# A change to a kernel

A Trainium2 kernel in Tile for eight cores. Each change is traced through the code before it is run; then its result is given, and at the end why.

## The inputs

From the reference program:

~~~python
kernel_name = 'mk_adj_preln_d1_adj_r2_1c4a02'
_drawn_inputs = setup_float32
def setup_float32(seed: int=0):
    np.random.seed(seed)
    _w = jnp.asarray
    def _rec_inputs():
        import jax
        import jax.numpy as jnp
        _gk = jax.random.key(0)
        x = 7.22e-05 + 1 * jax.random.normal(jax.random.fold_in(_gk, 1), (16, 512, 512), jnp.float32)
        _a = jax.random.bernoulli(jax.random.fold_in(_gk, 2), 0.03125, (16, 512, 512))
        _a = jnp.logical_or(_a, jnp.swapaxes(_a, -1, -2))
        _a = jnp.logical_or(_a, jnp.eye(512, dtype=bool))
        _af = _a.astype(jnp.float32)
        _af = _af * jax.random.uniform(jax.random.fold_in(_gk, 3), (16, 512, 512), jnp.float32, 0.05, 4.42607)
        adj = _af
        return (x, adj)
    x, adj = _rec_inputs()
    def _L0_gnn_setup():
        import jax, jax.numpy as jnp
        import numpy as np
        NUM_HEADS = 16
        key = jax.random.key(0)
        ks = jax.random.split(key, 7)
        B, N, D = (16, 256, 512)
        return {'x': jax.random.normal(ks[0], (B, N, D), dtype=jnp.float32), 'spatial_encoding': jax.random.normal(ks[1], (B, N, N), dtype=jnp.float32), 'edge_encoding': jax.random.normal(ks[2], (B, N, N), dtype=jnp.float32), 'Wq': jax.random.normal(ks[3], (D, D), dtype=jnp.float32) * D ** (-0.5), 'Wk': jax.random.normal(ks[4], (D, D), dtype=jnp.float32) * D ** (-0.5), 'Wv': jax.random.normal(ks[5], (D, D), dtype=jnp.float32) * D ** (-0.5), 'Wo': jax.random.normal(ks[6], (D, D), dtype=jnp.float32) * D ** (-0.5)}
    _L0_gnn_all = _L0_gnn_setup()
    _L0_gnn_in = {k: v for k, v in _L0_gnn_all.items() if k in ('Wq', 'Wk', 'Wv', 'Wo')}
    del _L0_gnn_all
    return {'x': x, 'adj': adj, 'L0_gnn_Wq': _L0_gnn_in['Wq'], 'L0_gnn_Wk': _L0_gnn_in['Wk'], 'L0_gnn_Wv': _L0_gnn_in['Wv'], 'L0_gnn_Wo': _L0_gnn_in['Wo']}
def setup_float32(seed=0):
    import zlib
    import numpy as np
    out = dict(_drawn_inputs(seed))
    spreads = {}
    factors = {'L0_gnn_Wq': 3.249, 'L0_gnn_Wk': 3.203}
    for name, (base, spread) in spreads.items():
        noise = np.random.default_rng([zlib.crc32(name.encode()), seed]).standard_normal(out[name].shape)
        drawn = base * np.exp(spread * noise) if base else spread * noise
        out[name] = jnp.asarray(drawn.astype(out[name].dtype))
    for name, factor in factors.items():
        out[name] = (out[name] * factor).astype(out[name].dtype)
    return out
def setup_inputs():
    return {k: jnp.asarray(v).astype(jnp.bfloat16) for k, v in setup_float32(0).items()}
~~~

## The kernel

This version passes the check below.

~~~python
import concourse.bass as bass
import concourse.mybir as mybir
import concourse.tile as tile
from concourse.libnrt import (
    PhysicalAddress,
    get_dma_mask_from_physical,
    logical_to_physical_core_id,
)
BF = mybir.dt.bfloat16
F32 = mybir.dt.float32
AF = mybir.ActivationFunctionType
ALU = mybir.AluOpType
ENG = mybir.EngineType
NB = 2
N = 512
D = 512
T = 4
G = 4
HPG = 4
HD = 32
SCALE = float(D) ** -0.5
EPS = 1e-5
SCHEDULE = [
    "D ls 0 0", "D ls 0 1", "D ls 0 2", "P wt q 0", "P wt k 0", "D wtE q 0", "D wtE k 0",
    "D ls 0 3", "D la 0 0", "P at 0 2", "D la 0 1", "P at 0 3", "A atE 0 2", "A atE 0 3",
    "D la 0 2", "P ht 0 1", "D htE 0 1", "P wt q 1", "D wtE q 1", "P at 0 0", "D la 0 3",
    "A atE 0 0", "P ht 0 2", "D htE 0 2", "P wt k 1", "P ht 0 3", "D wtE k 1", "D htE 0 3",
    "P at 0 1", "P ht 0 0", "A atE 0 1", "D htE 0 0", "P wt v 0", "P k 0 0", "D wtE v 0", "P q 0 1",
    "D kE 0 0", "P q 0 0", "D qE 0 1", "P k 0 1", "D qE 0 0", "D ls 1 0", "P S 0", "A kE 0 1",
    "P S 1", "D ls 1 1", "A exp 0", "P wt v 1", "P wt v 3", "D wtE v 1", "D wtE v 3", "P wt v 2",
    "D ls 1 2", "A exp 1", "P wt k 2", "P S 2", "D wtE v 2", "D wtE k 2", "P v 0 1", "A exp 2",
    "D bias 0", "P S 3", "P k 0 2", "D vE 0 1", "A exp 3", "D bias 1", "P S 4", "P v 0 2",
    "A exp 4", "D kE 0 2", "P S 5", "D vE 0 2", "P wt q 2", "A exp 5", "P S 6", "D wtE q 2",
    "D bias 2", "P v 0 3", "A exp 6", "P q 0 2", "D vE 0 3", "D bias 3", "P S 7", "A qE 0 2",
    "P v 0 0", "A exp 7", "D bias 4", "P S 8", "P wt q 3", "A exp 8", "D vE 0 0", "P S 9",
    "D wtE q 3", "P pv 0 0 0 4 0 2", "D bias 5", "A exp 9", "P S 10", "D pvE 0 0 0 4 0 2",
    "P pv 0 0 0 4 2 2", "A exp 10", "D bias 6", "P S 11", "P wt k 3", "A exp 11",
    "D pvE 0 0 0 4 2 2", "P S 12", "D wtE k 3", "P ot 0 0 0 4", "D bias 7", "P q 0 3", "A exp 12",
    "P S 13", "D otE 0 0 0 4", "D qE 0 3", "P pv 0 1 0 4 2 2", "A exp 13", "D bias 8", "P S 14",
    "P pv 0 1 0 4 0 2", "A exp 14", "D pvE 0 1 0 4 2 2", "P S 15", "D pvE 0 1 0 4 0 2", "P wt o 1",
    "A exp 15", "D wtE o 1", "P ot 0 1 0 4", "D bias 9", "P at 1 3", "A atE 1 3", "D otE 0 1 0 4",
    "D bias 10", "P at 1 0", "P at 1 2", "A atE 1 0", "A atE 1 2", "D bias 11", "P at 1 1",
    "A atE 1 1", "P k 0 3", "D ls 1 3", "P pv 0 2 0 4 0 2", "A kE 0 3", "D la 1 0", "D la 1 1",
    "P S 16", "D pvE 0 2 0 4 0 2", "P S 17", "A exp 16", "P ht 1 0", "D la 1 2", "P ht 1 1",
    "D htE 1 0", "D htE 1 1", "P ht 1 2", "D la 1 3", "A exp 17", "P pv 0 2 0 4 2 2", "D htE 1 2",
    "P S 18", "D pvE 0 2 0 4 2 2", "P ht 1 3", "A exp 18", "P S 19", "D htE 1 3", "P ot 0 2 0 4",
    "D bias 12", "P q 1 0", "A exp 19", "P S 20", "D otE 0 2 0 4", "D qE 1 0", "P k 1 0",
    "A exp 20", "D bias 13", "P q 1 1", "D kE 1 0", "A qE 1 1", "D bias 14", "P S 21", "P S 22",
    "A exp 21", "P wt o 0", "P k 1 1", "D wtE o 0", "A exp 22", "P wt o 2", "D kE 1 1", "P S 23",
    "D wtE o 2", "P wt o 3", "D bias 15", "P q 1 2", "A exp 23", "P S 24", "D wtE o 3", "D qE 1 2",
    "P pv 0 3 0 4 2 2", "A exp 24", "D bias 16", "P S 25", "P k 1 3", "A exp 25",
    "D pvE 0 3 0 4 2 2", "D kE 1 3", "P k 1 2", "D bias 17", "P q 1 3", "A kE 1 2", "D bias 18",
    "P S 26", "A qE 1 3", "P S 27", "A exp 26", "P pv 0 3 0 4 0 2", "P v 1 1", "D pvE 0 3 0 4 0 2",
    "A exp 27", "P S 28", "D vE 1 1", "P ot 0 3 0 4", "A exp 28", "D otE 0 3 0 4", "P S 29",
    "D bias 19", "P v 1 3", "A exp 29", "P op 0 2", "D vE 1 3", "D bias 20", "P S 30", "P op 0 0",
    "A exp 30", "D opE 0 2", "P S 31", "D opE 0 0", "P op 0 1", "A exp 31", "D bias 21", "P S 32",
    "P v 1 0", "A exp 32", "D opE 0 1", "D bias 22", "P S 33", "P v 1 2", "A vE 1 0", "D bias 23",
    "P S 34", "A vE 1 2", "P op 0 3", "P pv 1 2 0 2 0 4", "D opE 0 3", "X ex 0", "P pv 1 0 0 2 0 4",
    "D pvE 1 2 0 2 0 4", "P pv 1 1 0 2 0 4", "A exp 33", "D pvE 1 0 0 2 0 4", "P ot 1 2 0 2",
    "D pvE 1 1 0 2 0 4", "A exp 34", "P S 35", "D otE 1 2 0 2", "D bias 24", "P ot 1 1 0 2",
    "P pv 1 3 0 2 0 4", "A exp 35", "P S 36", "D otE 1 1 0 2", "D pvE 1 3 0 2 0 4",
    "P pv 1 0 2 1 0 4", "A exp 36", "D pvE 1 0 2 1 0 4", "P ot 1 3 0 2", "P S 37", "D otE 1 3 0 2",
    "P ot 1 0 2 1", "D bias 25", "P ot 1 0 0 2", "A exp 37", "P S 38", "D otE 1 0 2 1",
    "D otE 1 0 0 2", "P pv 1 1 2 1 0 4", "D bias 26", "A exp 38", "P op 1 1", "D pvE 1 1 2 1 0 4",
    "P S 39", "D opE 1 1", "P ot 1 1 2 1", "P S 40", "A exp 39", "D otE 1 1 2 1", "D bias 27",
    "P pv 1 2 2 1 0 4", "P op 1 0", "A exp 40", "D pvE 1 2 2 1 0 4", "P S 41", "D opE 1 0",
    "X ex 1", "P ot 1 2 2 1", "A exp 41", "D otE 1 2 2 1", "P S 42", "D bias 28",
    "P pv 1 3 2 1 0 4", "D pvE 1 3 2 1 0 4", "A exp 42", "P pv 1 0 3 1 0 4", "D bias 29",
    "P ot 1 3 2 1", "D pvE 1 0 3 1 0 4", "D otE 1 3 2 1", "D bias 30", "P pv 1 1 3 1 0 4",
    "P ot 1 0 3 1", "D pvE 1 1 3 1 0 4", "D otE 1 0 3 1", "D bias 31", "P pv 1 2 3 1 0 4",
    "P op 1 2", "D pvE 1 2 3 1 0 4", "D opE 1 2", "X ex 2", "P pv 1 3 3 1 0 4", "P ot 1 2 3 1",
    "D pvE 1 3 3 1 0 4", "D otE 1 2 3 1", "P ot 1 3 3 1", "P ot 1 1 3 1", "D otE 1 3 3 1",
    "D otE 1 1 3 1", "P op 1 3", "D opE 1 3", "X ex 3",
]
def input_shard_spec():
    ax = ("core_a", "core_b", "hbm")
    return {"x": (ax, None, None), "adj": (ax, None, None)}
def kernel(tc, ins, outs):
    nc = tc.nc
    out = outs[0]
    x, adj = ins["x"], ins["adj"]
    wins = {k: ins["L0_gnn_W" + k] for k in "qkvo"}
    with (
        tc.sbuf_pool(name="const", bufs=1) as cp,
        tc.sbuf_pool(name="work", bufs=2) as wp,
        tc.psum_pool(name="ps", bufs=3) as ps,
    ):
        ident = cp.tile([128, 128], BF, name="ident")
        nc.gpsimd.memset(ident[:], 1.0)
        nc.gpsimd.affine_select(
            out=ident[:], in_=ident[:], compare_op=ALU.is_equal, fill=0.0,
            base=0, pattern=[[-1, 128]], channel_multiplier=1,
        )
        epsn = cp.tile([128, 1], F32, name="epsn")
        nc.gpsimd.memset(epsn[:], -0.5)
        chunks = [(0, 0, 4), (1, 0, 2), (1, 2, 1), (1, 3, 1)]
        recv = [cp.tile([128, 7, L * D], BF, name=f"recv{i}") for i, (_, _, L) in enumerate(chunks)]
        xs = [cp.tile([128, T, D], BF, name=f"xs{b}") for b in range(NB)]
        an = [cp.tile([128, T, N], BF, name=f"an{b}") for b in range(NB)]
        wn = {k: cp.tile([128, 4, D], BF, name=f"wn_{k}", tag="wn", bufs=3) for k in "qkvo"}
        wt = {k: cp.tile([128, 4, D], BF, name=f"wt_{k}") for k in "qkvo"}
        def load_x(b, ts, eng):
            eng.dma_start(
                out=xs[b][:, ts, :], in_=x[b].rearrange("(p t) d -> p t d", t=T)[:, ts, :]
            )
        def load_w(k, cs, eng):
            eng.dma_start(
                out=wn[k][:, cs, :], in_=wins[k].rearrange("(c p) d -> p c d", p=128)[:, cs, :]
            )
        def load_adj(b, eng):
            eng.dma_start(out=an[b][:], in_=adj[b].rearrange("(p t) m -> p t m", t=T))
        load_x(0, slice(0, 1), nc.sync)
        load_x(0, slice(1, 2), nc.scalar)
        load_x(0, slice(2, 3), nc.sync)
        load_x(0, slice(3, 4), nc.scalar)
        load_w("q", slice(0, 1), nc.sync)
        load_w("k", slice(0, 1), nc.scalar)
        load_adj(0, nc.sync)
        load_w("q", slice(1, 4), nc.sync)
        load_w("k", slice(1, 4), nc.sync)
        load_w("v", slice(0, 4), nc.sync)
        load_x(1, slice(0, 4), nc.sync)
        load_adj(1, nc.sync)
        load_w("o", slice(0, 4), nc.sync)
        va = [cp.tile([128, T, 16, HD + 1], BF, name=f"va{b}") for b in range(NB)]
        for b in range(NB):
            nc.gpsimd.memset(va[b][:, :, :, HD:HD + 1], 1.0)
        hT = [cp.tile([128, 4, N], BF, name=f"hT{b}", tag="hy", bufs=3) for b in range(NB)]
        ET = [cp.tile([128, T, N], BF, name=f"ET{b}") for b in range(NB)]
        qT = [[cp.tile([128, N], BF, name=f"qT{b}{g}") for g in range(G)] for b in range(NB)]
        kT = [[cp.tile([128, N], BF, name=f"kT{b}{g}") for g in range(G)] for b in range(NB)]
        osb = [cp.tile([128, T, D], BF, name=f"osb{b}") for b in range(NB)]
        oT = [[cp.tile([128, N], BF, name=f"oT{b}{g}") for g in range(G)] for b in range(NB)]
        ysb = [cp.tile([128, T, D], BF, name=f"y{b}", tag="hy", bufs=3) for b in range(NB)]
        def m_tile(dt=F32):
            return ps.tile([128, 2048 // mybir.dt.size(dt)], dt, name="m", tag="m", bufs=2)
        held = {}
        def transpose_n(srcs):
            pt = m_tile(BF)
            for i, s in enumerate(srcs):
                nc.tensor.transpose(pt[:, i * 128:(i + 1) * 128], s, ident[:])
            n = len(srcs)
            return pt[:, :n * 128].rearrange("p (a b) -> p a b", a=n)
        def evac(eng, dst, src, scale=None):
            if eng == "A":
                if scale is None:
                    nc.scalar.copy(dst, src)
                else:
                    nc.scalar.mul(dst, src, scale)
            elif scale is None:
                nc.vector.tensor_copy(dst, src)
            else:
                nc.vector.tensor_scalar(dst, src, scale, None, ALU.mult)
        def wt_pe(k, eb):
            return transpose_n([wn[k][:, eb, dk * 128:(dk + 1) * 128] for dk in range(4)])
        def wt_ev(eng, pt, k, eb):
            evac(eng, wt[k][:, :, eb * 128:(eb + 1) * 128], pt)
        xh, st, mv, ve, rs = {}, {}, {}, {}, {}
        def ln_stats(b, t):
            if t == 0:
                xh[b] = wp.tile([128, T, D], BF, name="xh", tag="xh", bufs=1)
                st[b] = wp.tile([128, T, 6], F32, name="st")
                mv[b] = wp.tile([128, T, 2], F32, name="mv")
                ve[b] = wp.tile([128, T], F32, name="ve")
                rs[b] = wp.tile([128, T], F32, name="rs")
            nc.vector.bn_stats(st[b][:, t, :], xs[b][:, t, :])
            nc.vector.bn_aggr(mv[b][:, t, :], st[b][:, t, :])
            if t % 2 == 1:
                h = slice(t - 1, t + 1)
                nc.vector.tensor_scalar(ve[b][:, h], mv[b][:, h, 1], EPS, None, ALU.add)
                nc.gpsimd.tensor_tensor(
                    rs[b][:, h], ve[b][:, h], epsn[:].to_broadcast([128, 2]), ALU.pow
                )
        def ln_apply(b, t):
            nc.vector.tensor_scalar(
                xh[b][:, t, :], xs[b][:, t, :], mv[b][:, t, 0:1], rs[b][:, t:t + 1],
                ALU.subtract, ALU.mult,
            )
        def ht_pe(b, t):
            return transpose_n([xh[b][:, t, dk * 128:(dk + 1) * 128] for dk in range(4)])
        def ht_ev(eng, pt, b, t):
            dst = hT[b][:, :, t * 128:(t + 1) * 128]
            if eng == "A":
                nc.scalar.activation(dst, pt, AF.Relu)
            else:
                nc.vector.tensor_scalar(dst, pt, 0.0, None, ALU.max)
        def at_pe(b, t):
            cols = an[b][:].rearrange("p t (q u) -> p t u q", u=T)
            return transpose_n([cols[:, tt, t, :] for tt in range(T)])
        def at_ev(eng, pt, b, t):
            nc.scalar.activation(
                ET[b][:, t, :].rearrange("p (a c) -> p a c", a=4), pt, AF.Exp, scale=2.0
            )
        def proj(k, b, g):
            pm = m_tile()
            for dk in range(4):
                nc.tensor.matmul(
                    pm[:], lhsT=wt[k][:, dk, g * 128:(g + 1) * 128], rhs=hT[b][:, dk, :],
                    start=dk == 0, stop=dk == 3,
                )
            return pm
        def q_ev(eng, pm, b, g):
            evac(eng, qT[b][g][:], pm[:], SCALE)
        def k_ev(eng, pm, b, g):
            evac(eng, kT[b][g][:], pm[:])
        def v_pe(b, t):
            pm = m_tile()
            for dk in range(4):
                nc.tensor.matmul(
                    pm[:], lhsT=hT[b][:, dk, t * 128:(t + 1) * 128], rhs=wt["v"][:, dk, :],
                    start=dk == 0, stop=dk == 3,
                )
            return pm
        def v_ev(eng, pm, b, t):
            evac(eng, va[b][:, t, :, :HD], pm[:].rearrange("p (h d) -> p h d", d=HD))
        NV = 32
        RING = 9
        ring = cp.tile([128, 4 * RING, 512], BF, name="ring")
        visits = [(0, g, 0, 4, u) for g in range(G) for u in range(4)]
        visits += [(1, g, t0, L, u) for t0, L in ((0, 2), (2, 1), (3, 1)) for g in range(G)
                   for u in range(L)]
        slot = {}
        for i, v in enumerate(visits):
            slot[v] = (i % RING) * 4
        def scores(k):
            S = ps.tile([128, 3, 512], F32, name="S", tag="S", bufs=2)
            units = range(3 * k, min(3 * k + 3, 4 * NV))
            for i in range(4):
                for n, un in enumerate(units):
                    b, g, t0, L, u = visits[un // 4]
                    h4, W = un % 4, 128 * L
                    per = 512 // W
                    if i >= per:
                        continue
                    mt = u * per + i
                    r = slice(h4 * HD, (h4 + 1) * HD)
                    nc.tensor.matmul(
                        S[:, n, i * W:(i + 1) * W],
                        lhsT=kT[b][g][r, mt * 128:(mt + 1) * 128],
                        rhs=qT[b][g][r, t0 * 128:t0 * 128 + W],
                        start=True, stop=True, tile_position=(h4 * HD, 0),
                    )
            return S
        def expo(S, k):
            s0, n = (3 * k) % (4 * RING), min(3, 4 * NV - 3 * k)
            nc.scalar.activation(ring[:, s0:s0 + n, :], S[:, :n, :], AF.Exp)
        def bias(i):
            b, g, t0, L, u = visits[i]
            W = 128 * L
            per = 512 // W
            s0 = slot[b, g, t0, L, u]
            P = ring[:, s0:s0 + 4, :].rearrange("p h (i w) -> p h i w", w=W)
            e = ET[b][:, u * per:(u + 1) * per, t0 * 128:t0 * 128 + W]
            nc.vector.tensor_tensor(
                P, P, e.unsqueeze(1).to_broadcast([128, HPG, per, W]), ALU.mult
            )
        def pv_pe(b, g, t0, L, h0, nh):
            per = 4 // L
            om = m_tile()
            ov = om[:, :L * nh * (HD + 1)].rearrange("p (l j c) -> p l j c", l=L, j=nh)
            for l in range(L):
                for j in range(nh):
                    for mt in range(T):
                        s0 = slot[b, g, t0, L, mt // per] + h0 + j
                        w0 = (mt % per) * 128 * L + l * 128
                        nc.tensor.matmul(
                            ov[:, l, j, :],
                            lhsT=ring[:, s0, w0:w0 + 128],
                            rhs=va[b][:, mt, g * HPG + h0 + j, :],
                            start=mt == 0, stop=mt == T - 1,
                        )
            return ov
        def pv_ev(eng, ov, b, g, t0, L, h0, nh):
            rec = wp.tile([128, L, nh, 1], F32, name="rec", tag="rec", bufs=4)
            c0 = (g * HPG + h0) * HD
            nc.vector.reciprocal(rec[:], ov[:, :, :, HD:HD + 1])
            nc.vector.tensor_tensor(
                osb[b][:, t0:t0 + L, c0:c0 + nh * HD].rearrange("p l (j c) -> p l j c", j=nh),
                ov[:, :, :, :HD], rec[:].to_broadcast([128, L, nh, HD]), ALU.mult,
            )
        def ot_pe(b, g, t0, L):
            return transpose_n([osb[b][:, t0 + l, g * 128:(g + 1) * 128] for l in range(L)])
        def ot_ev(eng, pt, b, g, t0, L):
            nc.vector.tensor_copy(
                oT[b][g][:, t0 * 128:(t0 + L) * 128].rearrange("p (a c) -> p a c", a=L), pt
            )
        def op_pe(b, t):
            pm = m_tile()
            for g in range(G):
                nc.tensor.matmul(
                    pm[:], lhsT=oT[b][g][:, t * 128:(t + 1) * 128], rhs=wt["o"][:, g, :],
                    start=g == 0, stop=g == G - 1,
                )
            return pm
        def op_ev(eng, pm, b, t):
            nc.vector.tensor_tensor(ysb[b][:, t, :], pm[:], xs[b][:, t, :], ALU.add)
        with tc.collective(
            replica_groups=[list(range(8))], shared_outs=[r[:] for r in recv], sems=len(chunks)
        ) as cc:
            def exchange(ci):
                b, t0, L = chunks[ci]
                mine = ysb[b][:, t0:t0 + L, :].rearrange("p t d -> p (t d)")
                for arm in tc.SwitchCoreId([ENG.Pool, ENG.SP], n=128):
                    lead = arm.logical - arm.logical % 8
                    root = logical_to_physical_core_id(lead, arm.node_id_4)
                    if arm.logical == lead:
                        total = 0
                        for r in range(1, 8):
                            other = logical_to_physical_core_id(lead + r, arm.node_id_4)
                            total += bin(get_dma_mask_from_physical(other, root)).count("1")
                        rows = out.rearrange("(r b) (p t) d -> r b p t d", b=NB, t=T)
                        nc.sync.dma_start(
                            out=rows[0, b, :, t0:t0 + L, :], in_=ysb[b][:, t0:t0 + L, :]
                        )
                        if ci == 0:
                            cc.wait_entry_barrier(synchronizes=[])
                        cc.wait_inc(cc.sems[ci], total, acquire=[recv[ci][:]])
                        for r in range(1, 8):
                            nc.sync.dma_start(
                                out=rows[r, b, :, t0:t0 + L, :],
                                in_=recv[ci][:, r - 1, :].rearrange("p (t d) -> p t d", t=L),
                            )
                    else:
                        pa = PhysicalAddress.from_phys(root, node_id=arm.node_id_4)
                        cc.remote_dma(
                            recv[ci][:, arm.logical - lead - 1, :], mine,
                            remote_sem=cc.sems[ci], pid=pa.pnc, routing_id=pa.rid,
                            dma_engine_mask=get_dma_mask_from_physical(int(arm) % 128, root),
                        )
            starts = {
                "wt": wt_pe, "at": at_pe, "ht": ht_pe, "v": v_pe, "pv": pv_pe, "ot": ot_pe,
                "op": op_pe, "S": scores,
                "q": lambda b, g: proj("q", b, g), "k": lambda b, g: proj("k", b, g),
            }
            ends = {
                "wt": wt_ev, "at": at_ev, "ht": ht_ev, "v": v_ev, "pv": pv_ev, "ot": ot_ev,
                "op": op_ev, "q": q_ev, "k": k_ev,
            }
            others = {"ls": ln_stats, "la": ln_apply, "bias": bias, "ex": exchange}
            with tc.manual_schedule(engines={ENG.PE, ENG.DVE, ENG.Activation}):
                warm = m_tile()
                for _ in range(40):
                    nc.tensor.matmul(warm[:, :128], lhsT=ident[:], rhs=ident[:], start=True, stop=True)
                for step in SCHEDULE:
                    eng, name, *args = step.split()
                    args = tuple(int(a) if a.isdigit() else a for a in args)
                    if name == "exp":
                        expo(held.pop(("S",) + args), *args)
                    elif name in starts:
                        held[(name,) + args] = starts[name](*args)
                    elif name in others:
                        others[name](*args)
                    else:
                        ends[name[:-1]](eng, held.pop((name[:-1],) + args), *args)
~~~

## The check

Each version is built for the chip and then run in the instruction-level simulator with its race detector on. The run must end, and the outputs must be finite and agree with the reference within bounds. A version can fail by a data race, a semaphore race, a deadlock, NaN or inf, wrong values, a read of memory that it has not written, or a refusal by the build. The simulator fills memory that was never written with NaN and refuses most reads of bytes that still belong to an earlier tile. Tile gives a tile its slot at its first write; tiles of one tag take their slots in the order in which the code first writes them, while other ready work may be reordered; a deadlock over slots is found when the kernel is built. The race detector takes semaphore waits and drains, with what follows from them, as order. Queue order serves between TensorE's matmuls and transposes, except in the row-tile case below; on another engine it does not order a compute instruction's write after an earlier compute instruction's read, whatever the distance. It also counts as data races, when nothing orders them, two engines on one PSUM bank and 32-partition quadrant, reads included; two matmuls from different row tiles of one tiling mode into one bank and quadrant; and two Pool instructions in which different Q7 cores both read or both write the same 16 partitions, the cores being counted from each operand's start partition. A wait on an engine's compute instruction covers its earlier compute instructions. Most reads of SBUF or PSUM bytes last written under another tensor's name are refused, padding included.

## Change 1, to the kernel above

~~~diff
--- before.py
+++ after.py
@@ -11,6 +11,7 @@
 AF = mybir.ActivationFunctionType
 ALU = mybir.AluOpType
 ENG = mybir.EngineType
+GUARD_ENGINES = [ENG.PE, ENG.Activation, ENG.DVE]
 NB = 2
 N = 512
 D = 512
@@ -20,57 +21,65 @@
 HD = 32
 SCALE = float(D) ** -0.5
 EPS = 1e-5
+NORM2 = 768.0
+SUM_LO, SUM_HI = 2.4787522e-3, 2.3538527e17
 SCHEDULE = [
-    "D ls 0 0", "D ls 0 1", "D ls 0 2", "P wt q 0", "P wt k 0", "D wtE q 0", "D wtE k 0",
-    "D ls 0 3", "D la 0 0", "P at 0 2", "D la 0 1", "P at 0 3", "A atE 0 2", "A atE 0 3",
-    "D la 0 2", "P ht 0 1", "D htE 0 1", "P wt q 1", "D wtE q 1", "P at 0 0", "D la 0 3",
-    "A atE 0 0", "P ht 0 2", "D htE 0 2", "P wt k 1", "P ht 0 3", "D wtE k 1", "D htE 0 3",
-    "P at 0 1", "P ht 0 0", "A atE 0 1", "D htE 0 0", "P wt v 0", "P k 0 0", "D wtE v 0", "P q 0 1",
-    "D kE 0 0", "P q 0 0", "D qE 0 1", "P k 0 1", "D qE 0 0", "D ls 1 0", "P S 0", "A kE 0 1",
-    "P S 1", "D ls 1 1", "A exp 0", "P wt v 1", "P wt v 3", "D wtE v 1", "D wtE v 3", "P wt v 2",
-    "D ls 1 2", "A exp 1", "P wt k 2", "P S 2", "D wtE v 2", "D wtE k 2", "P v 0 1", "A exp 2",
-    "D bias 0", "P S 3", "P k 0 2", "D vE 0 1", "A exp 3", "D bias 1", "P S 4", "P v 0 2",
-    "A exp 4", "D kE 0 2", "P S 5", "D vE 0 2", "P wt q 2", "A exp 5", "P S 6", "D wtE q 2",
-    "D bias 2", "P v 0 3", "A exp 6", "P q 0 2", "D vE 0 3", "D bias 3", "P S 7", "A qE 0 2",
-    "P v 0 0", "A exp 7", "D bias 4", "P S 8", "P wt q 3", "A exp 8", "D vE 0 0", "P S 9",
-    "D wtE q 3", "P pv 0 0 0 4 0 2", "D bias 5", "A exp 9", "P S 10", "D pvE 0 0 0 4 0 2",
-    "P pv 0 0 0 4 2 2", "A exp 10", "D bias 6", "P S 11", "P wt k 3", "A exp 11",
-    "D pvE 0 0 0 4 2 2", "P S 12", "D wtE k 3", "P ot 0 0 0 4", "D bias 7", "P q 0 3", "A exp 12",
-    "P S 13", "D otE 0 0 0 4", "D qE 0 3", "P pv 0 1 0 4 2 2", "A exp 13", "D bias 8", "P S 14",
-    "P pv 0 1 0 4 0 2", "A exp 14", "D pvE 0 1 0 4 2 2", "P S 15", "D pvE 0 1 0 4 0 2", "P wt o 1",
-    "A exp 15", "D wtE o 1", "P ot 0 1 0 4", "D bias 9", "P at 1 3", "A atE 1 3", "D otE 0 1 0 4",
-    "D bias 10", "P at 1 0", "P at 1 2", "A atE 1 0", "A atE 1 2", "D bias 11", "P at 1 1",
-    "A atE 1 1", "P k 0 3", "D ls 1 3", "P pv 0 2 0 4 0 2", "A kE 0 3", "D la 1 0", "D la 1 1",
-    "P S 16", "D pvE 0 2 0 4 0 2", "P S 17", "A exp 16", "P ht 1 0", "D la 1 2", "P ht 1 1",
-    "D htE 1 0", "D htE 1 1", "P ht 1 2", "D la 1 3", "A exp 17", "P pv 0 2 0 4 2 2", "D htE 1 2",
-    "P S 18", "D pvE 0 2 0 4 2 2", "P ht 1 3", "A exp 18", "P S 19", "D htE 1 3", "P ot 0 2 0 4",
-    "D bias 12", "P q 1 0", "A exp 19", "P S 20", "D otE 0 2 0 4", "D qE 1 0", "P k 1 0",
-    "A exp 20", "D bias 13", "P q 1 1", "D kE 1 0", "A qE 1 1", "D bias 14", "P S 21", "P S 22",
-    "A exp 21", "P wt o 0", "P k 1 1", "D wtE o 0", "A exp 22", "P wt o 2", "D kE 1 1", "P S 23",
-    "D wtE o 2", "P wt o 3", "D bias 15", "P q 1 2", "A exp 23", "P S 24", "D wtE o 3", "D qE 1 2",
-    "P pv 0 3 0 4 2 2", "A exp 24", "D bias 16", "P S 25", "P k 1 3", "A exp 25",
-    "D pvE 0 3 0 4 2 2", "D kE 1 3", "P k 1 2", "D bias 17", "P q 1 3", "A kE 1 2", "D bias 18",
-    "P S 26", "A qE 1 3", "P S 27", "A exp 26", "P pv 0 3 0 4 0 2", "P v 1 1", "D pvE 0 3 0 4 0 2",
-    "A exp 27", "P S 28", "D vE 1 1", "P ot 0 3 0 4", "A exp 28", "D otE 0 3 0 4", "P S 29",
-    "D bias 19", "P v 1 3", "A exp 29", "P op 0 2", "D vE 1 3", "D bias 20", "P S 30", "P op 0 0",
-    "A exp 30", "D opE 0 2", "P S 31", "D opE 0 0", "P op 0 1", "A exp 31", "D bias 21", "P S 32",
-    "P v 1 0", "A exp 32", "D opE 0 1", "D bias 22", "P S 33", "P v 1 2", "A vE 1 0", "D bias 23",
-    "P S 34", "A vE 1 2", "P op 0 3", "P pv 1 2 0 2 0 4", "D opE 0 3", "X ex 0", "P pv 1 0 0 2 0 4",
-    "D pvE 1 2 0 2 0 4", "P pv 1 1 0 2 0 4", "A exp 33", "D pvE 1 0 0 2 0 4", "P ot 1 2 0 2",
-    "D pvE 1 1 0 2 0 4", "A exp 34", "P S 35", "D otE 1 2 0 2", "D bias 24", "P ot 1 1 0 2",
-    "P pv 1 3 0 2 0 4", "A exp 35", "P S 36", "D otE 1 1 0 2", "D pvE 1 3 0 2 0 4",
-    "P pv 1 0 2 1 0 4", "A exp 36", "D pvE 1 0 2 1 0 4", "P ot 1 3 0 2", "P S 37", "D otE 1 3 0 2",
-    "P ot 1 0 2 1", "D bias 25", "P ot 1 0 0 2", "A exp 37", "P S 38", "D otE 1 0 2 1",
-    "D otE 1 0 0 2", "P pv 1 1 2 1 0 4", "D bias 26", "A exp 38", "P op 1 1", "D pvE 1 1 2 1 0 4",
-    "P S 39", "D opE 1 1", "P ot 1 1 2 1", "P S 40", "A exp 39", "D otE 1 1 2 1", "D bias 27",
-    "P pv 1 2 2 1 0 4", "P op 1 0", "A exp 40", "D pvE 1 2 2 1 0 4", "P S 41", "D opE 1 0",
-    "X ex 1", "P ot 1 2 2 1", "A exp 41", "D otE 1 2 2 1", "P S 42", "D bias 28",
-    "P pv 1 3 2 1 0 4", "D pvE 1 3 2 1 0 4", "A exp 42", "P pv 1 0 3 1 0 4", "D bias 29",
-    "P ot 1 3 2 1", "D pvE 1 0 3 1 0 4", "D otE 1 3 2 1", "D bias 30", "P pv 1 1 3 1 0 4",
-    "P ot 1 0 3 1", "D pvE 1 1 3 1 0 4", "D otE 1 0 3 1", "D bias 31", "P pv 1 2 3 1 0 4",
-    "P op 1 2", "D pvE 1 2 3 1 0 4", "D opE 1 2", "X ex 2", "P pv 1 3 3 1 0 4", "P ot 1 2 3 1",
-    "D pvE 1 3 3 1 0 4", "D otE 1 2 3 1", "P ot 1 3 3 1", "P ot 1 1 3 1", "D otE 1 3 3 1",
-    "D otE 1 1 3 1", "P op 1 3", "D opE 1 3", "X ex 3",
+    "D st 0 0", "D st 0 1", "D ag 0 0", "D ag 0 1", "D ve 0 0", "D st 0 2", "P wt q 0", "P wt k 0",
+    "A wtE q 0", "D st 0 3", "D wtE k 0", "D ag 0 2", "D ag 0 3", "D ve 0 1", "D la 0 0",
+    "P at 0 0", "P at 0 3", "D la 0 1", "A atE 0 0", "D la 0 2", "A atE 0 3", "P ht 0 0",
+    "D la 0 3", "D htE 0 0", "P wt q 1", "D wtE q 1", "P wt q 3", "D wtE q 3", "P wt k 3",
+    "D wtE k 3", "P wt k 1", "D wtE k 1", "P ht 0 2", "D htE 0 2", "P ht 0 3", "D htE 0 3",
+    "P wt v 3", "D wtE v 3", "P wt v 0", "D wtE v 0", "P at 0 1", "D st 1 0", "A atE 0 1",
+    "P wt v 1", "D wtE v 1", "P at 0 2", "D st 1 1", "P ht 0 1", "A atE 0 2", "D htE 0 1",
+    "P at 1 0", "D ag 1 0", "D ag 1 1", "P k 0 1", "D ve 1 0", "A atE 1 0", "D st 1 2", "P k 0 0",
+    "D kE 0 1", "D st 1 3", "P wt o 2", "A kE 0 0", "D wtE o 2", "D ag 1 2", "P at 1 3", "D ag 1 3",
+    "P q 0 0", "D ve 1 1", "A atE 1 3", "D la 1 0", "D la 1 1", "P k 0 3", "D qE 0 0", "P S 0",
+    "D sq 0 0", "A kE 0 3", "P S 1", "A exp 0", "D la 1 2", "P ht 1 1", "P rw 0", "D htE 1 1",
+    "D rwE 0", "P ht 1 2", "D la 1 3", "A exp 1", "P wt k 2", "D htE 1 2", "P S 2", "D wtE k 2",
+    "P ht 1 3", "P wt v 2", "D htE 1 3", "A exp 2", "P S 3", "D wtE v 2", "D bias 0", "P q 0 1",
+    "A exp 3", "P v 1 2", "D qE 0 1", "D bias 1", "P S 4", "A vE 1 2", "P v 0 0", "A exp 4",
+    "D bias 2", "P S 5", "P v 1 3", "A exp 5", "D vE 0 0", "P S 6", "D vE 1 3", "P wt q 2",
+    "A exp 6", "D wtE q 2", "P wt o 3", "D bias 3", "P S 7", "P q 0 2", "A exp 7", "D wtE o 3",
+    "P S 8", "D qE 0 2", "P k 0 2", "D bias 4", "A exp 8", "P S 9", "P q 0 3", "D kE 0 2",
+    "A exp 9", "D bias 5", "P S 10", "P v 0 2", "A exp 10", "D qE 0 3", "P S 11", "D vE 0 2",
+    "P v 0 3", "D bias 6", "A exp 11", "P S 12", "P v 0 1", "D bias 7", "A vE 0 3", "P S 13",
+    "A vE 0 1", "P at 1 2", "D bias 8", "P pv 0 0 0 4 2 2", "A atE 1 2", "P pv 0 1 0 4 2 2",
+    "D pvE 0 0 0 4 2 2", "P pv 0 0 0 4 0 2", "D pvE 0 1 0 4 2 2", "D sq 0 1", "P pv 0 1 0 4 0 2",
+    "A exp 12", "D pvE 0 0 0 4 0 2", "D pvE 0 1 0 4 0 2", "P ot 0 0 0 4", "A exp 13", "P S 14",
+    "D otE 0 0 0 4", "P nm 0 1", "P wt o 0", "D nmE 0 1", "D wtE o 0", "P ht 1 0", "A exp 14",
+    "P S 15", "D htE 1 0", "P v 1 1", "D bias 9", "A exp 15", "P S 16", "D vE 1 1", "P q 1 1",
+    "D bias 10", "A exp 16", "P S 17", "P k 1 0", "D qE 1 1", "A exp 17", "P S 18", "D kE 1 0",
+    "P q 1 0", "D bias 11", "A exp 18", "P S 19", "P q 1 2", "D qE 1 0", "A exp 19", "P S 20",
+    "D qE 1 2", "P pv 0 2 0 4 0 2", "D bias 12", "A exp 20", "P S 21", "P q 1 3",
+    "D pvE 0 2 0 4 0 2", "A exp 21", "D bias 13", "P S 22", "P v 1 0", "D bias 14", "A qE 1 3",
+    "P S 23", "A vE 1 0", "P k 1 3", "D bias 15", "P pv 0 2 0 4 2 2", "A kE 1 3",
+    "P pv 0 3 0 4 2 2", "A exp 22", "D pvE 0 2 0 4 2 2", "P k 1 2", "D pvE 0 3 0 4 2 2", "A exp 23",
+    "P nm 0 0", "D kE 1 2", "D nmE 0 0", "D sq 0 2", "P ot 0 2 0 4", "P at 1 1", "D otE 0 2 0 4",
+    "A atE 1 1", "D sq 0 3", "P nm 0 2", "P rw 1", "D nmE 0 2", "A sq 1 0", "P nm 0 3", "D rwE 1",
+    "D nmE 0 3", "P wt o 1", "D bias 16", "P pv 0 3 0 4 0 2", "X hint", "A wtE o 1", "P k 1 1",
+    "D pvE 0 3 0 4 0 2", "D bias 17", "P ot 0 3 0 4", "A kE 1 1", "A otE 0 3 0 4", "P S 24",
+    "A sq 1 1", "P S 25", "P nm 1 0", "A exp 24", "D nmE 1 0", "P nm 1 1", "D sq 1 2",
+    "P pv 1 0 0 2 0 4", "D nmE 1 1", "D sq 1 3", "A exp 25", "P nm 1 2", "D pvE 1 0 0 2 0 4",
+    "P S 26", "D nmE 1 2", "P nm 1 3", "A exp 26", "P ot 0 1 0 4", "D nmE 1 3", "P S 27",
+    "D otE 0 1 0 4", "P fl", "P ot 1 0 0 2", "D flE", "A exp 27", "P S 28", "D otE 1 0 0 2",
+    "D bias 18", "X G", "P S 29", "P op 0 1", "A exp 28", "D bias 19", "P op 0 0", "A exp 29",
+    "D opE 0 1", "P S 30", "D opE 0 0", "X ex 0", "P pv 1 1 0 2 0 4", "A exp 30", "D bias 20",
+    "P S 31", "P op 0 2", "D pvE 1 1 0 2 0 4", "A exp 31", "D bias 21", "P S 32", "P ot 1 1 0 2",
+    "A opE 0 2", "P S 33", "D otE 1 1 0 2", "A exp 32", "D bias 22", "P pv 1 2 0 2 0 4", "P op 0 3",
+    "D pvE 1 2 0 2 0 4", "A exp 33", "D bias 23", "P S 34", "A opE 0 3", "X ex 1", "P ot 1 2 0 2",
+    "P S 35", "D otE 1 2 0 2", "A exp 34", "D bias 24", "P pv 1 3 0 2 0 4", "D pvE 1 3 0 2 0 4",
+    "A exp 35", "P pv 1 0 2 1 0 4", "P S 36", "D pvE 1 0 2 1 0 4", "P ot 1 3 0 2", "A exp 36",
+    "D otE 1 3 0 2", "P S 37", "D bias 25", "P op 1 1", "A exp 37", "D bias 26", "P S 38",
+    "P op 1 0", "D opE 1 1", "A exp 38", "D bias 27", "P S 39", "P pv 1 2 2 1 0 4", "A opE 1 0",
+    "X ex 2", "P S 40", "A exp 39", "D pvE 1 2 2 1 0 4", "P pv 1 3 2 1 0 4", "D bias 28",
+    "P pv 1 1 2 1 0 4", "A exp 40", "P S 41", "D pvE 1 3 2 1 0 4", "D pvE 1 1 2 1 0 4",
+    "P pv 1 0 3 1 0 4", "A exp 41", "P S 42", "D pvE 1 0 3 1 0 4", "P ot 1 1 2 1", "D otE 1 1 2 1",
+    "P ot 1 2 2 1", "A exp 42", "P ot 1 0 2 1", "D otE 1 2 2 1", "D bias 29", "P ot 1 3 2 1",
+    "A otE 1 0 2 1", "A otE 1 3 2 1", "P ot 1 0 3 1", "D bias 30", "A otE 1 0 3 1", "P op 1 2",
+    "D bias 31", "P pv 1 2 3 1 0 4", "A opE 1 2", "X ex 3", "P pv 1 1 3 1 0 4", "D pvE 1 2 3 1 0 4",
+    "D pvE 1 1 3 1 0 4", "P pv 1 3 3 1 0 4", "P ot 1 1 3 1", "D pvE 1 3 3 1 0 4", "A otE 1 1 3 1",
+    "P ot 1 3 3 1", "P ot 1 2 3 1", "A otE 1 3 3 1", "D otE 1 2 3 1", "P op 1 3", "A opE 1 3",
+    "X ex 4",
 ]
 def input_shard_spec():
     ax = ("core_a", "core_b", "hbm")
@@ -93,7 +102,8 @@
         )
         epsn = cp.tile([128, 1], F32, name="epsn")
         nc.gpsimd.memset(epsn[:], -0.5)
-        chunks = [(0, 0, 4), (1, 0, 2), (1, 2, 1), (1, 3, 1)]
+        chunks = [(0, 0, 2), (0, 2, 2), (1, 0, 2), (1, 2, 1), (1, 3, 1)]
+        last_groups = [(1,), (2, 3), (4, 5), (6, 7)]
         recv = [cp.tile([128, 7, L * D], BF, name=f"recv{i}") for i, (_, _, L) in enumerate(chunks)]
         xs = [cp.tile([128, T, D], BF, name=f"xs{b}") for b in range(NB)]
         an = [cp.tile([128, T, N], BF, name=f"an{b}") for b in range(NB)]
@@ -127,10 +137,20 @@
             nc.gpsimd.memset(va[b][:, :, :, HD:HD + 1], 1.0)
         hT = [cp.tile([128, 4, N], BF, name=f"hT{b}", tag="hy", bufs=3) for b in range(NB)]
         ET = [cp.tile([128, T, N], BF, name=f"ET{b}") for b in range(NB)]
-        qT = [[cp.tile([128, N], BF, name=f"qT{b}{g}") for g in range(G)] for b in range(NB)]
-        kT = [[cp.tile([128, N], BF, name=f"kT{b}{g}") for g in range(G)] for b in range(NB)]
+        qk = [cp.tile([128, G, 2, N], BF, name=f"qk{b}") for b in range(NB)]
         osb = [cp.tile([128, T, D], BF, name=f"osb{b}") for b in range(NB)]
-        oT = [[cp.tile([128, N], BF, name=f"oT{b}{g}") for g in range(G)] for b in range(NB)]
+        oT = [cp.tile([128, G, N], BF, name=f"oT{b}") for b in range(NB)]
+        ok = cp.tile([128, NB, G * 32 + 3 * T], BF, name="ok")
+        one = cp.tile([128, 1], BF, name="one")
+        nc.gpsimd.memset(one[:], 1.0)
+        two = cp.tile([128, 128], BF, name="two")
+        nc.gpsimd.tensor_scalar(two[:], ident[:], 2.0, None, ALU.mult)
+        hsel = cp.tile([128, 2, HPG], BF, name="hsel")
+        nc.gpsimd.memset(hsel[:], 0.0)
+        for h4 in range(HPG):
+            r = slice(h4 * HD, (h4 + 1) * HD)
+            nc.gpsimd.memset(hsel[r, 0, h4:h4 + 1], 1.0 / (NORM2 * SCALE * SCALE))
+            nc.gpsimd.memset(hsel[r, 1, h4:h4 + 1], 1.0 / NORM2)
         ysb = [cp.tile([128, T, D], BF, name=f"y{b}", tag="hy", bufs=3) for b in range(NB)]
         def m_tile(dt=F32):
             return ps.tile([128, 2048 // mybir.dt.size(dt)], dt, name="m", tag="m", bufs=2)
@@ -164,13 +184,12 @@
                 ve[b] = wp.tile([128, T], F32, name="ve")
                 rs[b] = wp.tile([128, T], F32, name="rs")
             nc.vector.bn_stats(st[b][:, t, :], xs[b][:, t, :])
+        def ln_aggr(b, t):
             nc.vector.bn_aggr(mv[b][:, t, :], st[b][:, t, :])
-            if t % 2 == 1:
-                h = slice(t - 1, t + 1)
-                nc.vector.tensor_scalar(ve[b][:, h], mv[b][:, h, 1], EPS, None, ALU.add)
-                nc.gpsimd.tensor_tensor(
-                    rs[b][:, h], ve[b][:, h], epsn[:].to_broadcast([128, 2]), ALU.pow
-                )
+        def ln_scale(b, half):
+            h = slice(2 * half, 2 * half + 2)
+            nc.vector.tensor_scalar(ve[b][:, h], mv[b][:, h, 1], EPS, None, ALU.add)
+            nc.gpsimd.tensor_tensor(rs[b][:, h], ve[b][:, h], epsn[:].to_broadcast([128, 2]), ALU.pow)
         def ln_apply(b, t):
             nc.vector.tensor_scalar(
                 xh[b][:, t, :], xs[b][:, t, :], mv[b][:, t, 0:1], rs[b][:, t:t + 1],
@@ -200,9 +219,9 @@
                 )
             return pm
         def q_ev(eng, pm, b, g):
-            evac(eng, qT[b][g][:], pm[:], SCALE)
+            evac(eng, qk[b][:, g, 0, :], pm[:], SCALE)
         def k_ev(eng, pm, b, g):
-            evac(eng, kT[b][g][:], pm[:])
+            evac(eng, qk[b][:, g, 1, :], pm[:])
         def v_pe(b, t):
             pm = m_tile()
             for dk in range(4):
@@ -236,8 +255,8 @@
                     r = slice(h4 * HD, (h4 + 1) * HD)
                     nc.tensor.matmul(
                         S[:, n, i * W:(i + 1) * W],
-                        lhsT=kT[b][g][r, mt * 128:(mt + 1) * 128],
-                        rhs=qT[b][g][r, t0 * 128:t0 * 128 + W],
+                        lhsT=qk[b][r, g, 1, mt * 128:(mt + 1) * 128],
+                        rhs=qk[b][r, g, 0, t0 * 128:t0 * 128 + W],
                         start=True, stop=True, tile_position=(h4 * HD, 0),
                     )
             return S
@@ -281,21 +300,140 @@
         def ot_pe(b, g, t0, L):
             return transpose_n([osb[b][:, t0 + l, g * 128:(g + 1) * 128] for l in range(L)])
         def ot_ev(eng, pt, b, g, t0, L):
-            nc.vector.tensor_copy(
-                oT[b][g][:, t0 * 128:(t0 + L) * 128].rearrange("p (a c) -> p a c", a=L), pt
-            )
+            evac(eng, oT[b][:, g, t0 * 128:(t0 + L) * 128].rearrange("p (a c) -> p a c", a=L), pt)
         def op_pe(b, t):
             pm = m_tile()
             for g in range(G):
                 nc.tensor.matmul(
-                    pm[:], lhsT=oT[b][g][:, t * 128:(t + 1) * 128], rhs=wt["o"][:, g, :],
-                    start=g == 0, stop=g == G - 1,
+                    pm[:], lhsT=oT[b][:, g, t * 128:(t + 1) * 128], rhs=wt["o"][:, g, :],
+                    start=g == 0, stop=False,
                 )
+            nc.tensor.matmul(pm[:], lhsT=ident[:], rhs=xs[b][:, t, :], start=False, stop=True)
             return pm
         def op_ev(eng, pm, b, t):
-            nc.vector.tensor_tensor(ysb[b][:, t, :], pm[:], xs[b][:, t, :], ALU.add)
+            evac(eng, ysb[b][:, t, :], pm[:])
+        sq = {}
+        def square(eng, b, g):
+            sq[b, g] = wp.tile([128, 2, N], BF, name="sq", tag="sq", bufs=2)
+            if eng == "A":
+                nc.scalar.activation(sq[b, g][:], qk[b][:, g], AF.Square)
+            else:
+                nc.vector.tensor_tensor(sq[b, g][:], qk[b][:, g], qk[b][:, g], ALU.mult)
+        def nm_pe(b, g):
+            pm = m_tile()
+            pv = pm[:, :32].rearrange("p (j t h) -> p j t h", j=2, t=T)
+            for j in range(2):
+                for t in range(T):
+                    nc.tensor.matmul(
+                        pv[:, j, t, :], lhsT=sq[b, g][:, j, t * 128:(t + 1) * 128],
+                        rhs=hsel[:, j, :], start=True, stop=True,
+                    )
+            return pm
+        def nm_ev(eng, pm, b, g):
+            nc.vector.tensor_scalar(ok[:, b, g * 32:(g + 1) * 32], pm[:, :32], 1.0, None, ALU.is_le)
+        def rw_pe(b):
+            pm = m_tile()
+            for t in range(T):
+                for mt in range(T):
+                    nc.tensor.matmul(
+                        pm[:, t:t + 1], lhsT=ET[b][:, mt, t * 128:(t + 1) * 128], rhs=one[:],
+                        start=mt == 0, stop=mt == T - 1,
+                    )
+            return pm
+        def rw_ev(eng, pm, b):
+            c = G * 32
+            for i, (v, op) in enumerate(
+                ((SUM_LO, ALU.is_ge), (SUM_HI, ALU.is_le), (float(N), ALU.not_equal))
+            ):
+                nc.vector.tensor_scalar(
+                    ok[:, b, c + i * T:c + (i + 1) * T], pm[:, :T], v, None, op
+                )
+        flag = cp.tile([1, 1], mybir.dt.int32, name="flag")
+        CHECKS = NB * (G * 32 + 3 * T)
+        def fl_pe():
+            pm = m_tile()
+            nc.tensor.matmul(
+                pm[0:1, :CHECKS], lhsT=one[:], rhs=ok[:].rearrange("p b c -> p (b c)"),
+                start=True, stop=True,
+            )
+            return pm
+        def fl_ev(eng, pm):
+            low = wp.tile([1, 1], F32, name="low")
+            nc.vector.tensor_reduce(
+                out=low[:], in_=pm[0:1, :CHECKS], op=ALU.min, axis=mybir.AxisListType.X
+            )
+            nc.vector.tensor_scalar(flag[:], low[:], 127.5, None, ALU.is_lt)
+        def safe_attention(b, room):
+            adjv = an[b][:].rearrange("p t (q u) -> p t u q", u=T)
+            of, pr = room[:, 0, :], room[:, 1, :]
+            pT = room[:, 2, :].rearrange("p (a c) -> p a c", a=T)
+            for nt in range(T):
+                for h in range(G * HPG):
+                    g, h4 = divmod(h, HPG)
+                    r = slice(h4 * HD, (h4 + 1) * HD)
+                    sm = m_tile()
+                    nc.tensor.matmul(
+                        sm[:], lhsT=two[:], rhs=adjv[:, nt], start=True, stop=False,
+                    )
+                    nc.tensor.matmul(
+                        sm[:], lhsT=qk[b][r, g, 0, nt * 128:(nt + 1) * 128],
+                        rhs=qk[b][r, g, 1, :], start=False, stop=True,
+                        tile_position=(h4 * HD, 0),
+                    )
+                    hi = wp.tile([128, 4], F32, name="hi", tag="hi", bufs=1)
+                    nc.vector.tensor_reduce(
+                        out=hi[:, 0:1], in_=sm[:], op=ALU.max, axis=mybir.AxisListType.X
+                    )
+                    nc.vector.tensor_reduce(
+                        out=hi[:, 1:2], in_=sm[:], op=ALU.min, axis=mybir.AxisListType.X
+                    )
+                    nc.vector.tensor_tensor(hi[:, 2:3], hi[:, 0:1], hi[:, 1:2], ALU.subtract)
+                    nc.vector.tensor_scalar(hi[:, 3:4], hi[:, 0:1], -1.0, None, ALU.mult)
+                    nc.scalar.activation(pr, sm[:], AF.Exp, bias=hi[:, 3:4])
+                    nc.vector.tensor_tensor(hi[:, 2:3], hi[:, 2:3], hi[:, 0:1], ALU.max)
+                    nc.vector.tensor_tensor(hi[:, 2:3], hi[:, 2:3], hi[:, 3:4], ALU.max)
+                    nc.vector.tensor_scalar(hi[:, 2:3], hi[:, 2:3], 0.0, None, ALU.is_gt)
+                    pt = transpose_n([pr[:, mt * 128:(mt + 1) * 128] for mt in range(T)])
+                    nc.vector.tensor_copy(pT, pt)
+                    om = m_tile()
+                    for mt in range(T):
+                        nc.tensor.matmul(
+                            om[:, :HD + 1], lhsT=pT[:, mt, :], rhs=va[b][:, mt, h, :],
+                            start=mt == 0, stop=mt == T - 1,
+                        )
+                    nc.vector.reciprocal(hi[:, 0:1], om[:, HD:HD + 1])
+                    nc.vector.tensor_scalar(
+                        of[:, h * HD:(h + 1) * HD], om[:, :HD], hi[:, 0:1], hi[:, 2:3],
+                        ALU.mult, ALU.mult,
+                    )
+                pt = transpose_n([of[:, g * 128:(g + 1) * 128] for g in range(G)])
+                nc.vector.tensor_copy(pT, pt)
+                pm = m_tile()
+                for g in range(G):
+                    nc.tensor.matmul(
+                        pm[:], lhsT=pT[:, g, :], rhs=wt["o"][:, g, :],
+                        start=g == 0, stop=g == G - 1,
+                    )
+                nc.vector.tensor_tensor(xs[b][:, nt, :], pm[:], xs[b][:, nt, :], ALU.add)
+        def guard():
+            bad = nc.values_load(flag[0:1, 0:1], engines=GUARD_ENGINES)
+            with tc.If(bad != 0, label="guard", preferred_fallthrough_block=True):
+                room = wp.tile([128, 4, D], BF, name="room", tag="xh", bufs=1)
+                for b in range(NB):
+                    safe_attention(b, room)
+                    nc.vector.memset(oT[b][:], 0.0)
+                b = NB - 1
+                nc.vector.memset(osb[b][:], 0.0)
+                nc.vector.memset(va[b][:, :, :, :HD], 0.0)
+                nc.vector.memset(qk[b][:], 0.0)
+                nc.vector.memset(ET[b][:], 1.0)
+                nc.vector.memset(ring[:], 1.0)
+                for key, S in held.items():
+                    assert key[0] == "S", key
+                    nc.vector.memset(S[:], 0.0)
         with tc.collective(
-            replica_groups=[list(range(8))], shared_outs=[r[:] for r in recv], sems=len(chunks)
+            replica_groups=[list(range(8))], shared_outs=[r[:] for r in recv],
+            sems=len(chunks) - 1 + len(last_groups),
         ) as cc:
             def exchange(ci):
                 b, t0, L = chunks[ci]
@@ -303,40 +441,45 @@
                 for arm in tc.SwitchCoreId([ENG.Pool, ENG.SP], n=128):
                     lead = arm.logical - arm.logical % 8
                     root = logical_to_physical_core_id(lead, arm.node_id_4)
+                    groups = [tuple(range(1, 8))] if ci < len(chunks) - 1 else last_groups
                     if arm.logical == lead:
-                        total = 0
-                        for r in range(1, 8):
-                            other = logical_to_physical_core_id(lead + r, arm.node_id_4)
-                            total += bin(get_dma_mask_from_physical(other, root)).count("1")
                         rows = out.rearrange("(r b) (p t) d -> r b p t d", b=NB, t=T)
                         nc.sync.dma_start(
                             out=rows[0, b, :, t0:t0 + L, :], in_=ysb[b][:, t0:t0 + L, :]
                         )
                         if ci == 0:
                             cc.wait_entry_barrier(synchronizes=[])
-                        cc.wait_inc(cc.sems[ci], total, acquire=[recv[ci][:]])
-                        for r in range(1, 8):
-                            nc.sync.dma_start(
-                                out=rows[r, b, :, t0:t0 + L, :],
-                                in_=recv[ci][:, r - 1, :].rearrange("p (t d) -> p t d", t=L),
-                            )
+                        for i, ranks in enumerate(groups):
+                            total = 0
+                            for r in ranks:
+                                other = logical_to_physical_core_id(lead + r, arm.node_id_4)
+                                total += bin(get_dma_mask_from_physical(other, root)).count("1")
+                            first, last = ranks[0] - 1, ranks[-1]
+                            cc.wait_inc(cc.sems[ci + i], total, acquire=[recv[ci][:, first:last, :]])
+                            for r in ranks:
+                                nc.sync.dma_start(
+                                    out=rows[r, b, :, t0:t0 + L, :],
+                                    in_=recv[ci][:, r - 1, :].rearrange("p (t d) -> p t d", t=L),
+                                )
                     else:
                         pa = PhysicalAddress.from_phys(root, node_id=arm.node_id_4)
+                        rank = arm.logical - lead
+                        i = [rank in ranks for ranks in groups].index(True)
                         cc.remote_dma(
-                            recv[ci][:, arm.logical - lead - 1, :], mine,
-                            remote_sem=cc.sems[ci], pid=pa.pnc, routing_id=pa.rid,
+                            recv[ci][:, rank - 1, :], mine,
+                            remote_sem=cc.sems[ci + i], pid=pa.pnc, routing_id=pa.rid,
                             dma_engine_mask=get_dma_mask_from_physical(int(arm) % 128, root),
                         )
             starts = {
                 "wt": wt_pe, "at": at_pe, "ht": ht_pe, "v": v_pe, "pv": pv_pe, "ot": ot_pe,
-                "op": op_pe, "S": scores,
+                "op": op_pe, "S": scores, "nm": nm_pe, "rw": rw_pe, "fl": fl_pe,
                 "q": lambda b, g: proj("q", b, g), "k": lambda b, g: proj("k", b, g),
             }
             ends = {
                 "wt": wt_ev, "at": at_ev, "ht": ht_ev, "v": v_ev, "pv": pv_ev, "ot": ot_ev,
-                "op": op_ev, "q": q_ev, "k": k_ev,
+                "op": op_ev, "q": q_ev, "k": k_ev, "nm": nm_ev, "rw": rw_ev, "fl": fl_ev,
             }
-            others = {"ls": ln_stats, "la": ln_apply, "bias": bias, "ex": exchange}
+            others = {"st": ln_stats, "ag": ln_aggr, "ve": ln_scale, "la": ln_apply, "bias": bias, "ex": exchange, "G": guard}
             with tc.manual_schedule(engines={ENG.PE, ENG.DVE, ENG.Activation}):
                 warm = m_tile()
                 for _ in range(40):
@@ -348,6 +491,12 @@
                         expo(held.pop(("S",) + args), *args)
                     elif name in starts:
                         held[(name,) + args] = starts[name](*args)
+                    elif name == "sq":
+                        square(eng, *args)
+                    elif name == "hint":
+                        tc.mark_branch_hint_location(
+                            "guard", "LikelyTaken", engines=GUARD_ENGINES
+                        )
                     elif name in others:
                         others[name](*args)
                     else:
~~~

### Trace

1. The hunks in order:
 - Constants: `GUARD_ENGINES`, `NORM2`, `SUM_LO`, `SUM_HI`.
 - `SCHEDULE`: a wholly new order for PE, DVE and Activation. It touches every `m` and `S` PSUM tile and the tags `wn`, `hy`, `xh`, `sq`.
 - `chunks` goes from four to five entries; `last_groups` is new; `recv` is re-cut.
 - `qT`/`kT` become `qk`; `oT` becomes one tile per b; new `ok`, `one`, `two`, `hsel`.
 - `ln_stats` is split into `st`, `ag`, `ve`.
 - `q_ev`, `k_ev` and `scores` index `qk`.
 - `ot_ev` uses `evac`; `op_pe` adds an identity matmul for `xs`; `op_ev` is a plain copy.
 - New `square`, `nm`, `rw`, `fl`, `safe_attention`, `guard`.
 - `exchange` splits the last chunk's wait over four semaphores.
 - Dispatch gains `sq`, `hint`, `G` and the new names.

2. SBUF space, bytes per partition, 32-byte padding.
 - Const pool: ident 256, epsn 32, recv 57344, xs 8192, an 8192, wn 12288, wt 16384, va 8448, hy 12288, ET 8192, qk 16384, osb 8192, oT 8192, ok 576, one 32, two 256, hsel 32, ring 36864, flag 32. Total 202176.
 - Work pool: xh 4096, st 192, mv 64, ve 64, rs 64, rec 128, sq 4096, low 64, hi 32. Total 8800.
 - The sum is 210976. The Trainium skill's SBUF page leaves about 208 KiB usable. It fits by about 1,800 bytes. PSUM is two `m` banks plus two `S` of three banks, which is 8.

3. The new order against the tag `wn`. The unchanged line is `wn = {k: cp.tile([128, 4, D], BF, name=f"wn_{k}", tag="wn", bufs=3) for k in "qkvo"}`: four tiles, three slots. First writes come in load order: `load_w("q", ...)`, `load_w("k", ...)`, `load_w("v", ...)`, and last `load_w("o", slice(0, 4), nc.sync)`. So `wn_q`, `wn_k` and `wn_v` take the three slots, and `wn_o` must reuse one of them. Its DMA cannot be issued until one earlier tile has had its last read. The only readers of `wn` are the PE transposes in `wt_pe`, `wn[k][:, eb, dk * 128:(dk + 1) * 128]`, one step per `eb`. Four steps release a tile.

4. Does one tile finish before PE first needs `wn_o`? The PE `wt` steps of the new list, in order:
 - q 0, k 0 (second line of the list)
 - q 1, q 3, k 3, k 1
 - v 3, v 0, v 1
 - **o 2**, in `"D st 1 3", "P wt o 2", "A kE 0 0", "D wtE o 2"`
 - k 2, in `"A exp 1", "P wt k 2"`
 - v 2, in `"P ht 1 3", "P wt v 2"`
 - q 2, in `"D vE 1 3", "P wt q 2"`
 - o 3, o 0, o 1

 At `P wt o 2` the reads done are q {0,1,3}, k {0,1,3}, v {0,1,3}. In each tile, block 2 is still unread, and its read stands later in PE's list.

5. Can anything move a later transpose ahead? The steps run inside `tc.manual_schedule(engines={ENG.PE, ENG.DVE, ENG.Activation})`, and PE gets `starts[name](*args)` in list order. PE is thus held to that order. The skill's TensorE page lets only LDWEIGHTS be pulled ahead; matmuls, transposes included, stay in program order.

 The cycle: `P wt o 2` waits for the `wn_o` load; that load waits for the release of `wn_q`, `wn_k` or `wn_v`; each release waits for `P wt q 2`, `P wt k 2` or `P wt v 2`; all three are behind `P wt o 2` on PE. It depends on no timing and on no choice among the three slots.

6. Was the old list free of this? There q ran 0, 1, 2, 3, with `P wt q 3` just after `P S 8`, and the first use, `P wt o 1`, came after `P S 15`. A slot was free by then. The new list hoists `wt o 2` without keeping that order. The suspicion becomes a finding: a slot deadlock.

7. Tag `sq`, two slots. Writes: 0 0, 0 1, 0 2, 0 3, 1 0, 1 1, 1 2, 1 3. Trips: `D sq 0 2` follows `P nm 0 1` and `P nm 0 0`; `A sq 1 0` follows `P nm 0 2`; `A sq 1 1` follows `P nm 0 3`; `D sq 1 2` follows `P nm 1 0`; `D sq 1 3` follows `P nm 1 1`. Closed: every reuse stands after its predecessor's last reader.

8. Tag `hy`, three slots: hT0, hT1, y0, and y1 reuses hT0. The last readers of hT0 (`P q 0 3`, `P k 0 2`, `P v 0 1`) come long before `D opE 1 1`. Closed.

9. Guard value on these inputs. `ok` is filled by eight `nm` steps (cols g*32 to g*32+31) and two `rw` steps (cols 128 to 139), all before `P fl`, so 280 columns have a writer.
 - For q, `hsel` holds 1/(768·SCALE²), so the test is |q|² ≤ 768. The expected |q|² per head is near 3.249²·0.5·32 = 169, so it holds.
 - Row sums of exp(2·adj) exceed 512 because the diagonal is positive, and stay far below `SUM_HI`.
 - The column sum is 128, not below 127.5, so `flag` is 0 and the `If` body would be skipped.

 Closed.

10. `held` at `X G`: `P S 28` was issued and `A exp 28` comes later; `flE`, `otE 1 0 0 2` and the others were popped. Only `("S", 28)` remains, so the assert on `key[0] == "S"` holds.

11. Pool writes of `hsel`: a full memset, then memsets starting at partitions 32, 64 and 96, whose bytes a different Q7 core wrote first. The write-after-write dependency is on one tile, and Tile tracks such dependencies and generates the semaphores; whether it also waits within Pool is not settled by the printed lines. At most possible, not certain.

12. Semaphores: `sems=len(chunks) - 1 + len(last_groups)` is 8. Chunks 0 to 3 use 0 to 3; chunk 4 uses `cc.sems[4 + i]`, i from 0 to 3, thus 4 to 7. Ranks 1; 2,3; 4,5; 6,7 cover seven senders, each in one group, and `recv[ci][:, first:last, :]` spans rows 0; 1 to 2; 3 to 4; 5 to 6. Closed.

13. `op_pe`: four matmuls with `stop=False` on the last, then `ident` by `xs` with `start=False, stop=True` in the same bank. All are full 128-row tiles in one group, so the residual is added once. Closed.

14. Weighing: the `wn` cycle of steps 3 to 5 is certain on every schedule and is met when the kernel is built, before any data moves. The Pool overlap is only possible and would come later. The forecast is that the build finds a deadlock over the slots of tag `wn`, with PE's `wt o 2` placed ahead of the last read of q, k and v.

Verdict before the run: it deadlocks (chance of passing: 3 in 100).

### Result

The version deadlocked.

~~~text
concourse.bass_interp.DeadlockException: Deadlock detected!
Tile wn_o_120 (needed by I-137, InstDMACopy from kernel.py::117) is waiting for a slot of tag 'wn' of pool 'const' (bufs=3); all of that tag's slots are held by wn_k_118, wn_q_117, wn_v_119.
If the tiles on a line above must be live at the same time, raise bufs= for their tag or give some of them another tag.
Core 0, ins I-371, InstMatmult from kernel.py::161 deadlocked waiting for instruction I-137, InstDMACopy from kernel.py::117 to complete in instruction I-371
Core 0, ins I-372, InstMatmult from kernel.py::161 deadlocked waiting for instruction I-137, InstDMACopy from kernel.py::117 to complete in instruction I-372
Core 0, ins I-372, InstMatmult from kernel.py::161 deadlocked waiting for instruction I-371, InstMatmult from kernel.py::161 to start in instruction I-372
Core 0, ins I-373, InstMatmult from kernel.py::161 deadlocked waiting for instruction I-371, InstMatmult from kernel.py::161 to start in instruction I-373
Core 0, ins I-374, InstMatmult from kernel.py::161 deadlocked waiting for instruction I-373, InstMatmult from concourse/kernel
~~~

## Trying a fix

Steps 3 to 5 of the trace found this fault. The message names `wn_o_120`, waited for by load I-137, with `wn_k_118`, `wn_q_117` and `wn_v_119` holding all three slots; matmuls I-371 to I-373 wait behind it. Its last line is cut. A repair must finish one holder before `P wt o 2`.

~~~diff
--- before.py
+++ after.py
@@ -33,5 +33,5 @@
     "P wt v 1", "D wtE v 1", "P at 0 2", "D st 1 1", "P ht 0 1", "A atE 0 2", "D htE 0 1",
     "P at 1 0", "D ag 1 0", "D ag 1 1", "P k 0 1", "D ve 1 0", "A atE 1 0", "D st 1 2", "P k 0 0",
-    "D kE 0 1", "D st 1 3", "P wt o 2", "A kE 0 0", "D wtE o 2", "D ag 1 2", "P at 1 3", "D ag 1 3",
+    "D kE 0 1", "D st 1 3", "P wt q 2", "A kE 0 0", "D wtE q 2", "D ag 1 2", "P at 1 3", "D ag 1 3",
     "P q 0 0", "D ve 1 1", "A atE 1 3", "D la 1 0", "D la 1 1", "P k 0 3", "D qE 0 0", "P S 0",
     "D sq 0 0", "A kE 0 3", "P S 1", "A exp 0", "D la 1 2", "P ht 1 1", "P rw 0", "D htE 1 1",
@@ -39,6 +39,6 @@
     "P ht 1 3", "P wt v 2", "D htE 1 3", "A exp 2", "P S 3", "D wtE v 2", "D bias 0", "P q 0 1",
     "A exp 3", "P v 1 2", "D qE 0 1", "D bias 1", "P S 4", "A vE 1 2", "P v 0 0", "A exp 4",
-    "D bias 2", "P S 5", "P v 1 3", "A exp 5", "D vE 0 0", "P S 6", "D vE 1 3", "P wt q 2",
-    "A exp 6", "D wtE q 2", "P wt o 3", "D bias 3", "P S 7", "P q 0 2", "A exp 7", "D wtE o 3",
+    "D bias 2", "P S 5", "P v 1 3", "A exp 5", "D vE 0 0", "P S 6", "D vE 1 3", "P wt o 2",
+    "A exp 6", "D wtE o 2", "P wt o 3", "D bias 3", "P S 7", "P q 0 2", "A exp 7", "D wtE o 3",
     "P S 8", "D qE 0 2", "P k 0 2", "D bias 4", "A exp 8", "P S 9", "P q 0 3", "D kE 0 2",
     "A exp 9", "D bias 5", "P S 10", "P v 0 2", "A exp 10", "D qE 0 3", "P S 11", "D vE 0 2",
~~~

With the two block-2 steps exchanged, q, k and v are all read out before `P wt o 2`, so `wn_o` has a slot. No space is added; a fourth buffer of 4096 bytes would exceed the roughly 1,800 left. Each exchanged pair keeps its places, so the two `m` slots turn over as before, and `P q 0 2` still follows `wtE q 2`. The deadlock may have hidden the possible Pool overlap on `hsel` or a refusal of the guard; both weigh less than the cure. Chance of passing: 82 in 100.

The patched version passed the check.

The run confirms that the exchanged order closes the slot cycle and that nothing hidden behind it failed; the patched version was not run on a chip. The patch cures the fault and gives up the early place of `wt o 2`. "A repair must finish one holder" is too narrow: `bufs=4` for `wn` would also serve, once about 2,300 bytes are freed elsewhere.

## Why change 1 failed

Once the slots of a tag are all taken, the next tile of that tag can be loaded only after an earlier holder's last read, and `tc.manual_schedule` fixes where those reads stand on PE. The rule comes from the code and the message. The same `bufs=3` line was safe in the starting kernel because `"P wt q 3"` completed q before `"P wt o 1"`, the first use of o.

On a chip. The build stops while the instructions are being ordered, so no program exists and nothing reaches a chip.

The trace in hindsight. The forecast before the run of change 1 was right, by the real cause. Steps 4 and 5 decided it. Step 4's order of the `wt` steps and step 5 hold; step 4 only misplaces `P wt q 0` and `P wt k 0`, which stand at the end of the new list's first line, not in its second.

The first result met the slot cycle before anything else. The patched version keeps the tile sizes and passed, so step 2's fit is borne out as well. Its pass also agrees with steps 7 to 10, 12 and 13, whose lines it leaves alone; the `If` body of the guard is skipped on these inputs by step 9, so its values were not tested.

Step 11, the Pool memsets of `hsel`, rested on an unprinted detail of the builder. The patched version keeps those lines and passed the simulator, which clears them only there.

To carry over. When a hand-fixed engine order is rewritten over tiles sharing fewer slots than tiles, list that engine's reads per tile: before the first use of the tile that must wait for a slot, some earlier holder must have had its last read.
